# A change to a kernel

A Trainium2 kernel in raw Bass. Each change is traced through the code before it is run; then its result is given, and at the end why.

## The inputs

From the reference program:

~~~python
kernel_name = 'mk_decoder_postln_d1_seqx_r4_4b40fe'
~~~

The reference program's inputs, by name, type and shape:

~~~text
x: float32 [4, 1024, 256]
ctx_1024: float32 [4, 64, 256]
L0_attn_Wq: float32 [256, 256]
L0_attn_bq: float32 [256]
L0_attn_Wk: float32 [256, 256]
L0_attn_bk: float32 [256]
L0_attn_Wv: float32 [256, 256]
L0_attn_bv: float32 [256]
L0_attn_Wo: float32 [256, 256]
L0_attn_bo: float32 [256]
L0_xattn_Wq: float32 [256, 256]
L0_xattn_bq: float32 [256]
L0_xattn_Wkv: float32 [512, 256]
L0_xattn_bkv: float32 [512]
L0_xattn_Wo: float32 [256, 256]
L0_xattn_bo: float32 [256]
L0_ffn_ln1_w: float32 [256]
L0_ffn_ln1_b: float32 [256]
L0_ffn_w_qkv: float32 [256, 768]
L0_ffn_w_proj: float32 [256, 256]
L0_ffn_ln2_w: float32 [256]
L0_ffn_ln2_b: float32 [256]
L0_ffn_gate_w: float32 [256, 8]
L0_ffn_gate_b: float32 [8]
L0_ffn_w1: float32 [8, 256, 1024]
L0_ffn_w2: float32 [8, 1024, 256]
~~~

## The kernel

This version passes the check below. Parts that the changes do not touch are left out, as marked.

~~~python
from contextlib import ExitStack
import numpy as np
import concourse.bass as bass
from concourse import mybir
F32 = mybir.dt.float32
BF16 = mybir.dt.bfloat16
I32 = mybir.dt.int32
U32 = mybir.dt.uint32
ALU = mybir.AluOpType
ACT = mybir.ActivationFunctionType
AX = mybir.AxisListType
ds = bass.ds
B, S, D, H = 4, 1024, 256, 16
DK = D // H
P = 128
TPB = S // P
NT = B * TPB
KT = D // P
# ... lines 19 to 23 left out
class Chain:
    def __init__(self, eng, sem, base=0):
        self.eng, self.sem, self.base, self.n = eng, sem, base, 0
    def link(self, ins):
        self.n += 1
        ins.then_inc(self.sem, 1)
        self.eng.wait_ge(self.sem, self.base + self.n)
def autocorrelation(nc, ctx, t, dram):
    def sb(name, shape, dt=F32):
        return ctx.enter_context(nc.sbuf_tensor("sb_" + name, shape, dt))
    def sem(name):
        return ctx.enter_context(nc.semaphore(name))
    X, ps = t["X"], t["ps"]
# ... lines 37 to 81 left out
    fold_steps, cross_steps, corr_steps, dve_steps, sort_steps = (sem("a_" + n) for n in (
# ... lines 83 to 85 left out
    with nc.Block() as block:
        @block.sync
        def _(sp):
# ... lines 89 to 111 left out
        def _(pool):
# ... lines 113 to 120 left out
        def _(pe):
# ... lines 122 to 134 left out
            def batch(b, last):
                pe.wait_ge(spectrum_T, 6 * (b + 1))
                for f in range(8):
                    r, q = f // 4, f % 4
                    if f < 4 and f % 2 == 0:
                        pe.wait_ge(corr_done, 2 + KT * b - 1 + f // 2)
                    elif f >= 4:
                        pe.wait_ge(qk_copied, 8 * b + f - 3)
                    for k in range(KT):
                        mm = pe.matmul(ps[4 + f % 4][:, :], xfT[:, k, r, q * P:(q + 1) * P], w_qk[:, k, :],
                                       start=(k == 0), stop=(k == KT - 1 and f != 3))
                    if f == 3:
                        mm = pe.matmul(ps[7][:, :], f0[:, :], b_qk[:, :], start=False, stop=True)
                    mm.then_inc(qk_done, 1)
                if not last:
                    forward(b + 1)
                pe.wait_ge(cross_done, b + 2)
                for c in range(KT):
                    cs = slice(c * P, (c + 1) * P)
                    for n, f in enumerate((0, 1, 4, 5)):
                        pe.matmul(ps[4 + 2 * c][:, :], cross[:, f, cs], inv_odd[:, n, :], start=(n == 0), stop=(n == 3))
                    for h in range(2):
                        for n in range(2):
                            mm = pe.matmul(ps[5 + 2 * c][:, h * 256:(h + 1) * 256], cross[:, 2 + h + 4 * n, cs],
                                           inv_even[:, 2 * h + n, :], start=(n == 0), stop=(n == 1))
                    mm.then_inc(inv_done, 1)
# ... lines 161 to 204 left out
        def _(act):
# ... lines 206 to 215 left out
            def batch(b, last):
                act.wait_ge(cross_done, b + 1)
                for f in range(8):
                    act.wait_ge(qk_done, 8 * b + f + 1)
                    act.activation(qk[:, f, :], ps[4 + f % 4][:, :], ACT.Identity).then_inc(qk_copied, 1)
                if not last:
                    turned(b + 1)
# ... lines 223 to 245 left out
        def _(dve):
# ... lines 247 to 255 left out
            def batch(b, last):
# ... lines 257 to 344 left out
def alone(eng, spare):
    eng.sem_inc(spare, 1)
def layer_stats(dve, ch, tiles, stats, mv, spare, count=TPB):
    row_stats(dve, ch, tiles, stats, spare, count)
    moments(dve, ch, stats, mv, spare, count)
# ... lines 350 to 360 left out
def cross_attention(nc, ctx, t, dram):
    def sb(name, shape, dt=F32):
        return ctx.enter_context(nc.sbuf_tensor("sb_b_" + name, shape, dt))
    def sem(name):
        return ctx.enter_context(nc.semaphore("b_" + name))
    X, ps, pz, ident, neg_half = t["X"], t["ps"], t["pz"], t["ident"], t["neg_half"]
# ... lines 367 to 379 left out
    ones_row = sb("ones_row", [1, P])
# ... lines 381 to 383 left out
    GT = 4
    NG = NT // GT
    assert TPB == 2 * GT
    stats = sb("stats", [P, GT, 6])
    mv = sb("mv", [P, GT, 2])
    rstd = sb("rstd", [P, GT])
# ... lines 390 to 397 left out
    yT = sb("yT", [P, 2, KT, P])
    w_in = sem("w_in")
    zeroed, k_done, k_copied, v_done = sem("zeroed"), sem("k_done"), sem("k_copied"), sem("v_done")
    kblk_done, vblk_done = sem("kblk_done"), sem("vblk_done")
    dve_steps = sem("dve_steps")
    spare = t["spare"]
    var_done, rstd_done, x_done, xs_done, bo_added, piece_done, piece_copied = (sem(n) for n in (
        "var_done", "rstd_done", "x_done", "xs_done", "bo_added", "piece_done", "piece_copied"))
    max_done, rec_done = sem("max_done"), sem("rec_done")
    scores, shifted, probs, probsT, probsT_copied, pv, y_done, yT_done, yT_copied, out_done, res_done = (
        sem(n) for n in ("scores", "shifted", "probs", "probsT", "probsT_copied", "pv", "y_done", "yT_done",
                         "yT_copied", "out_done", "res_done"))
    AHEAD = 6
    def need(eng, signal, value):
        if not isinstance(value, int) or value > 0:
            eng.wait_ge(signal, value)
    def over_slots(eng, slot):
        for r in range(TPB):
            slot(0, r)
        with eng.Fori(1, B - 1) as b:
            for r in range(TPB):
                slot(b, r)
        for r in range(TPB):
            slot(B - 1, r)
        for r in range(3):
            slot(B, r)
# ... lines 424 to 433 left out
    loads = [
# ... lines 435 to 445 left out
    with nc.Block() as block:
        @block.sync
        def _(sp):
# ... lines 449 to 451 left out
        def _(pool):
# ... lines 453 to 474 left out
        def _(pe):
# ... lines 476 to 503 left out
            def slot(b, r):
                n, u, v = tile(b, r, 0), tile(b, r, 2), tile(b, r, 3)
                if u is not None:
# ... lines 507 to 509 left out
                    for j in range(HP):
                        tr = pe.transpose(ps[4 + j // 4][:, j % 4 * P:(j % 4 + 1) * P],
                                          pr[:, r % 2, 2 * j:2 * j + 2, :].rearrange("p h c -> p (h c)"), ident[:, :])
                    tr.then_inc(probsT, 1)
                if v is not None:
                    pe.wait_ge(y_done, v + 1)
                    need(pe, res_done, v)
                    for k in range(KT):
                        tr = pe.transpose(ps[7][:, k * P:(k + 1) * P], y[:, (r - 3) % 2, k * P:(k + 1) * P], ident[:, :])
# ... lines 519 to 549 left out
        def _(act):
# ... lines 551 to 569 left out
            def slot(b, r):
                n, u, v = tile(b, r, 0), tile(b, r, 2), tile(b, r, 3)
                if u is not None:
                    act.wait_ge(probsT, u + 1)
                    need(act, pv, u - 1)
                    act.activation(prT[:, r % 2, :, :], pz[:, 4:6, :].rearrange("p q (j n) -> p (q j) n", j=4),
                                   ACT.Identity).then_inc(probsT_copied, 1)
                if v is not None:
                    act.wait_ge(yT_done, v + 1)
                    need(act, out_done, v - 1)
                    act.activation(yT[:, (r - 3) % 2, :, :], ps[7][:, 0:D].rearrange("p (k n) -> p k n", k=KT),
                                   ACT.Identity).then_inc(yT_copied, 1)
                if n is not None:
                    if piece(b, r):
                        take(*piece(b, r))
                    act.wait_ge(shifted, n + 1)
                    act.activation(pr[:, r % 2, :, :], pr[:, r % 2, :, :], ACT.Exp,
                                   scale=float(DK) ** -0.5).then_inc(probs, 1)
# ... lines 588 to 591 left out
        def _(dve):
# ... lines 593 to 599 left out
            def norm(g):
                ch = Chain(dve, dve_steps, 3 * g)
                tiles = X[:, ds(g * GT, GT), :]
# ... lines 603 to 606 left out
                for n in range(GT):
                    tp = dve.tensor_scalar(tiles[:, n, :], tiles[:, n, :], mv[:, n, 0:1], rstd[:, n:n + 1],
                                           ALU.subtract, ALU.mult)
                tp.then_inc(x_done, 1)
            def slot(b, r):
# ... lines 612 to 639 left out
def project_qkv(nc, ctx, t, dram):
    def sb(name, shape, dt=F32):
        return ctx.enter_context(nc.sbuf_tensor("sb_c_" + name, shape, dt))
    def sem(name):
        return ctx.enter_context(nc.semaphore("c_" + name))
    X, ps, pz, ident, neg_half, v_all = t["X"], t["ps"], t["pz"], t["ident"], t["neg_half"], t["v_all"]
# ... lines 646 to 648 left out
    stats = sb("stats", [P, TPB, 6])
    mv = sb("mv", [P, TPB, 2])
    rstd = sb("rstd", [P, TPB])
# ... lines 652 to 655 left out
    w_in, dve_steps = sem("w_in"), sem("dve_steps")
    spare = t["spare"]
    var_done, rstd_done, xs_done, xT_done, xT_copied = (sem(n) for n in (
# ... lines 659 to 661 left out
    stored = [sem("stored0"), sem("stored1")]
    v_done, v_copied = sem("v_done"), sem("v_copied")
    U = 2 * KT
    loads = [(w[:, :, :], dram["w_qkv"].rearrange("(k p) n -> p k n", p=P)),
             (ln_w[:, :], dram["ln1_w"]), (ln_b[:, :], dram["ln1_b"])]
    with nc.Block() as block:
        @block.sync
        def _(sp):
# ... lines 670 to 685 left out
        def _(pool):
# ... lines 687 to 705 left out
        def _(pe):
            pe.wait_ge(w_in, 16 * len(loads))
            with pe.Fori(0, B) as b:
                pe.wait_ge(xs_done, 2 * (b + 1))
                for n in range(TPB):
                    for k in range(KT):
                        tr = pe.transpose(ps[2 * (n // 4) + k][:, n % 4 * P:(n % 4 + 1) * P],
# ... lines 713 to 735 left out
        def _(act):
            act.sem_inc(v_copied, 2)
            act.wait_ge(w_in, 16 * len(loads))
            def middle(b, u):
                act.wait_ge(rest_done, U * b + u + 1)
                act.activation(parts[:, u % 2, 1, :], rest[:, u % 2, :], ACT.Identity).then_inc(mid_done, 1)
            with act.Fori(0, B) as b:
# ... lines 743 to 747 left out
                for u in range(U):
# ... lines 749 to 751 left out
                    act.wait_ge(stored[u % 2], 16 + 48 * (U // 2 * b + u // 2))
                    act.activation(parts[:, u % 2, 0, :], pz[:, 4 + 2 * (u % 2):6 + 2 * (u % 2), :].rearrange("p q n -> p (q n)"),
                                   ACT.Identity, scale=float(DK) ** -0.5 if u < KT else 1.0).then_inc(high_done, 1)
                middle(b, U - 1)
                for u in range(2):
                    act.wait_ge(v_done, 2 * b + u + 1)
                    act.activation(v_all[:, ds(b * H, H), 4 * u:4 * u + 4, :],
                                   pz[:, 4 + 2 * u:6 + 2 * u, :].rearrange("p q (r h d) -> p h (q r) d", r=2, h=H),
                                   ACT.Identity).then_inc(v_copied, 1)
        @block.vector
        def _(dve):
            def first_half(b, r):
                row_stats(dve, Chain(dve, dve_steps, 6 * b + 3 * r), X[:, ds(b * TPB, TPB), :], stats, spare, TPB)
            def second_half(b, r):
                moments(dve, Chain(dve, dve_steps, 6 * b + 3 * r + 1), stats, mv, spare, TPB)
                dve.sem_inc(var_done, 1)
            def norm(b, r):
                tiles = X[:, ds(b * TPB, TPB), :]
                dve.wait_ge(rstd_done, 2 * b + r + 1)
                for n in range(TPB):
                    tp = dve.tensor_scalar((tiles, xs)[r][:, n, :], tiles[:, n, :], mv[:, n, 0:1], rstd[:, n:n + 1],
                                           ALU.subtract, ALU.mult)
                tp.then_inc(xs_done, 1)
                dve.wait_ge(xs_done, 2 * b + r + 1)
            def units(b, last):
# ... lines 777 to 780 left out
                for u in range(U):
                    dve.wait_ge(high_done, U * b + u + 1)
                    dve.wait_ge(low_done, 2 + U * b + u - 1)
                    dve.scalar_tensor_tensor(out=rest[:, u % 2, :],
                                             in0=pz[:, 4 + 2 * (u % 2):6 + 2 * (u % 2), :].rearrange("p q n -> p (q n)"),
                                             scalar=float(DK) ** -0.5 if u < KT else 1.0, in1=parts[:, u % 2, 0, :],
                                             op0=ALU.mult, op1=ALU.subtract).then_inc(rest_done, 1)
# ... lines 788 to 796 left out
def self_attention(nc, ctx, t, dram):
    def sb(name, shape, dt=F32):
        return ctx.enter_context(nc.sbuf_tensor("sb_m_" + name, shape, dt))
    def sem(name):
        return ctx.enter_context(nc.semaphore("m_" + name))
    ps, ident, v_all, y_all = t["ps"], t["ident"], t["v_all"], t["y_all"]
# ... lines 803 to 820 left out
    y_rec, spare = sem("y_rec"), t["spare"]
    scores2, exped, pv, y_copied, yT_done, y_stored, pool_steps = (sem(n) for n in (
# ... lines 823 to 836 left out
    with nc.Block() as block:
        @block.sync
        def _(sp):
            def load(g, i):
                for dst, src, rows in ((q_s, "q_parts", ((0, 3), (0, 2), (0, 1))), (k_s, "k_parts", (0, 1, 2))):
                    at = 0
                    for n, r in zip((3, 2, 1), rows):
                        for j in range(n):
                            part = (r[0] + j) if src == "q_parts" else r
                            sp.dma_start(dst[at:at + DK, i, :], dram[src][part, ds(g * DK, DK), :]).then_inc(q_in[i], 16)
                            at += DK
            load(0, 0)
            def slot(s, par, it, edge):
                if has(s, -1, edge):
                    if not (edge == 0 and s + 1 < NB):
                        sp.wait_ge(scores2, 2 * TPB * (s + 2 - NB))
                    load(s + 1, (par + 1) % NB)
                if has(s, 1, edge):
                    i, _ = turn(par, it, 1)
                    sp.wait_ge(split_done, s)
                    for r in range(3):
                        sp.dma_start(q_s[R + r:R + r + 1, i, :].rearrange("o (t n) -> o t n", t=TPB),
                                     mx_parts[:, (par - 1) % 2, r, :]).then_inc(max_in[i], 16)
# ... lines 860 to 867 left out
        def _(pool):
# ... lines 869 to 871 left out
            def slot(s, par, it, edge):
                if has(s, 2, edge):
                    if not (edge == 0 and s - 4 < 0):
                        pool.wait_ge(pv, TPB * (s - 3))
                    alone(pool, spare)
                    pool.tensor_copy(v_s[:, par % 2, :, 0:DK],
                                     v_all[:, ds(s - 2, 1), :, :].rearrange("p o n d -> p (o n) d")).then_inc(v_in, 1)
                if has(s, 1, edge):
                    c = Chain(pool, pool_steps, (s - 1) * LINKS1)
                    mp = mx_parts[:, (par - 1) % 2, :, :]
                    i, use = turn(par, it, 3)
                    if not (edge == 0 and s < 3):
                        pool.wait_ge(max_in[i], 48 * use)
                    pool.wait_ge(mxT_read, s)
                    alone(pool, spare)
                    c.link(pool.tensor_copy(mp[:, 0, :], mxT[:, :]))
                    c.link(pool.tensor_tensor(mx_rest[:, :], mxT[:, :], mp[:, 0, :], ALU.subtract))
                    alone(pool, spare)
                    c.link(pool.tensor_copy(mp[:, 1, :], mx_rest[:, :]))
                    pool.tensor_tensor(mp[:, 2, :], mx_rest[:, :], mp[:, 1, :], ALU.subtract).then_inc(split_done, 1)
            slots(pool, slot)
        @block.tensor
        def _(pe):
            pe.wait_ge(set_up, 3)
            def free_bank(read, g, par, j, edge):
                n = 2 * TPB * par + j
                if n == 0:
                    need = 2 * TPB * g
                elif n < 3:
                    need = 0
                else:
                    need = 2 * TPB * g + j - 2
                if not isinstance(need, int) or need > 0:
                    pe.wait_ge(read, need)
# ... lines 906 to 915 left out
            def slot(s, par, it, edge):
                one, two, three = has(s, 0, edge), has(s, 2, edge), has(s, 3, edge)
                if one:
                    i, use = turn(par, it, 0)
                    pe.wait_ge(q_in[i], 12 * 16 * use)
                if two:
                    i2, use2 = turn(par, it, 2)
                for k in range(TPB):
                    if one:
                        for h in range(2):
                            j = 2 * k + h
                            bank = free_bank(maxed, s, par, j, edge)
                            pe.matmul(ps[bank][:, :], q_s[0:R, i, k * P:(k + 1) * P],
                                      k_s[0:R, i, h * 512:(h + 1) * 512], start=True, stop=True).then_inc(scores1, 1)
                    if two:
# ... lines 931 to 934 left out
                        for h in range(2):
                            j = 2 * k + h
                            bank = 3 + free_bank(exped, e, par, j, edge)
# ... lines 938 to 940 left out
                    if k < 2:
                        if three:
                            sums(s - 3, (par - 3) % 2, TPB - 2 + k, False)
                    elif two:
                        sums(s - 2, par % 2, k - 2, edge == 0 and s == 2)
                    if k == 1 and has(s, 1, edge):
# ... lines 947 to 949 left out
                        pe.transpose(ps[7][0:TPB, 0:P], neg_mx[:, (par - 1) % 2, :], ident[:, :]).then_inc(mxT_done, 1)
                    if k == 4 and three:
# ... lines 952 to 956 left out
                        for r in range(2):
                            tr = pe.transpose(ps[7][:, r * P:(r + 1) * P], y_raw[:, r * P:(r + 1) * P], ident[:, :])
                        tr.then_inc(yT_done, 1)
            slots(pe, slot)
        @block.scalar
        def _(act):
            def slot(s, par, it, edge):
                two, three = has(s, 2, edge), has(s, 3, edge)
                for k in range(TPB):
                    if two:
                        e = s - 2
                        for h in range(2):
                            j = 2 * k + h
                            act.wait_ge(scores2, 2 * TPB * e + j + 1)
                            if h == 0 and not (edge == 0 and s == 2 and k < 4):
                                act.wait_ge(pv, TPB * e + k - 3)
                            act.activation(pT[:, k % 4, h * 512:(h + 1) * 512], ps[3 + (2 * TPB * par + j) % 3][:, :],
                                           ACT.Exp).then_inc(exped, 1)
                    if k == 2 and has(s, 1, edge):
                        act.wait_ge(mxT_done, s)
                        if not (edge == 0 and s < 2):
                            act.wait_ge(split_done, s - 1)
                        act.activation(mxT[:, :], ps[7][0:TPB, 0:P], ACT.Identity).then_inc(mxT_read, 1)
                    if k == 1 and three:
                        act.wait_ge(pv, TPB * (s - 2))
                        if not (edge == 0 and s == 3):
                            act.wait_ge(yT_done, s - 3)
                        act.activation(y_raw[:, :], ps[6][:, 0:256], ACT.Identity).then_inc(y_copied, 1)
            slots(act, slot)
        @block.vector
        def _(dve):
            dve.memset(k_s[R:R + 3, :, :], 1.0).then_inc(set_up, 1)
            def slot(s, par, it, edge):
                one, three = has(s, 0, edge), has(s, 3, edge)
                for j in range(2 * TPB):
                    if one:
                        dve.wait_ge(scores1, 2 * TPB * s + j + 1)
                        dve.tensor_reduce(mx2[:, par % 2, j // 2, j % 2:j % 2 + 1], ps[(2 * TPB * par + j) % 3][:, :],
                                          AX.X, ALU.max).then_inc(maxed, 1)
                    if j == 0 and has(s, 1, edge):
                        dve.wait_ge(maxed, 2 * TPB * s)
                        dve.tensor_reduce(neg_mx[:, (par - 1) % 2, :], mx2[:, (par - 1) % 2, :, :], AX.X, ALU.max,
                                          negate=True).then_inc(neg_done, 1)
                    yt = ps[7][:, 0:256].rearrange("p (r j d) -> p j r d", r=2, j=4)
                    if j == 10 and three:
                        dve.wait_ge(yT_done, s - 2)
                        dve.reciprocal(rec[:, :].rearrange("p (j r) -> p j r", j=4), yt[:, :, :, DK]).then_inc(y_rec, 1)
                    if j == 11 and three:
                        dve.wait_ge(y_rec, s - 2)
                        dve.tensor_tensor(
                            y_all[:, ds(s - 3, 1), :, :].rearrange("p o (j r) d -> p (o j) r d", j=4), yt[:, :, :, 0:DK],
                            rec[:, :].rearrange("p (j r) -> p j r", j=4).unsqueeze(3).broadcast_to([P, 4, 2, DK]),
                            ALU.mult).then_inc(y_stored, 1)
            slots(dve, slot)
def gate(nc, ctx, t, dram):
    def sb(name, shape, dt=F32):
        return ctx.enter_context(nc.sbuf_tensor("sb_g_" + name, shape, dt))
    def sem(name):
        return ctx.enter_context(nc.semaphore("g_" + name))
# ... lines 1016 to 1044 stand in the diff
            for dst, src in loads:
# ... lines 1046 to 1173 stand in the diff
    def sem(name):
        return ctx.enter_context(nc.semaphore("r_" + name))
    ps, logits, owner, token_from, token_to = (t[n] for n in ("ps", "logits", "owner", "token_from", "token_to"))
    E = dram["gate_w"].shape[1]
    J = dram["slot"].shape[1]
    before = sb("before", [P, P])
    every = sb("every", [P, P])
    prefer = sb("prefer", [P, E])
    starts = sb("starts", [P, NT])
    count = sb("count", [P, P])
    token = sb("token", [P, NT])
    slot_no = sb("slot_no", [P, J])
    best = sb("best", [P, NT])
    hot = sb("hot", [P, NT, E])
    rank = sb("rank", [P, NT])
    ranked = sb("ranked", [P, NT, E])
    total = sb("total", [P, E, NT])
    until = sb("until", [P, E, NT])
    place = sb("place", [P, E, NT])
    wide = sb("wide", [P, E, NT])
    blocks = sb("blocks", [P, E])
    blocks_until = sb("blocks_until", [P, E])
    base = sb("base", [P, E])
    row = sb("row", [P, NT])
    row_i = sb("row_i", [P, NT], I32)
    block_i = sb("block_i", [P, NT], I32)
    in_block_i = sb("in_block_i", [P, NT], I32)
    block_of = sb("block_of", [P, NT])
    in_block = sb("in_block", [P, NT])
    less = sb("less", [P, NT])
    at_block = sb("at_block", [P, NT, J])
    at_place = sb("at_place", [P, NT, P])
    found = sb("found", [P, J])
    nearest = sb("nearest", [P, J])
    reached = sb("reached", [1, J, E])
    owner_f = sb("owner_f", [1, J])
    w_in, ones_set, hot_done, counted, steps, at_done, found_done = (sem(n) for n in (
        "w_in", "ones_set", "hot_done", "counted", "steps", "at_done", "found_done"))
    loads = [(before[:, :], dram["before"]), (prefer[:, :], dram["prefer"]), (starts[:, :], dram["starts"]),
             (count[:, :], dram["count"]), (token[:, :], dram["token"]), (slot_no[:, :], dram["slot"])]
    CH = 8
    with nc.Block() as block:
        @block.sync
        def _(sp):
            for dst, src in loads:
                sp.dma_start(dst, src).then_inc(w_in, 16)
        @block.gpsimd
        def _(pool):
            pool.memset(every[:, :], 1.0).then_inc(ones_set, 1)
        @block.tensor
        def _(pe):
            pe.wait_ge(w_in, 16 * len(loads))
# ... lines 1226 to 1236 left out
        def _(dve):
            dve.wait_ge(w_in, 16 * len(loads))
            ch = Chain(dve, steps)
            def over_e(ap):
                return ap.unsqueeze(2).broadcast_to([P, NT, E])
            ch.link(dve.tensor_reduce(best[:, :], logits[:, :, :], AX.X, ALU.max))
            ch.link(dve.tensor_tensor(hot[:, :, :], logits[:, :, :], over_e(best[:, :]), ALU.is_equal))
            ch.link(dve.tensor_tensor(ranked[:, :, :], hot[:, :, :],
                                      prefer[:, :].unsqueeze(1).broadcast_to([P, NT, E]), ALU.mult))
            ch.link(dve.tensor_reduce(rank[:, :], ranked[:, :, :], AX.X, ALU.max))
# ... lines 1247 to 1251 left out
            for e in range(E):
                sc = dve.tensor_tensor_scan(until[:, e, :], every[:, 0:NT], total[:, e, :], 0.0, ALU.mult, ALU.add)
            ch.link(sc)
            ch.link(dve.tensor_tensor(place[:, :, :], until[:, :, :], total[:, :, :], ALU.subtract))
            ch.link(dve.tensor_tensor(place[:, :, :], place[:, :, :],
                                      ps[0][:, 0:NT * E].rearrange("p (n e) -> p e n", e=E), ALU.add))
            ch.link(dve.tensor_tensor(wide[:, :, :], until[:, :, NT - 1:NT].broadcast_to([P, E, NT]),
                                      starts[:, :].unsqueeze(1).broadcast_to([P, E, NT]), ALU.is_gt))
            ch.link(dve.tensor_reduce(blocks[:, :], wide[:, :, :], AX.X, ALU.add))
            ch.link(dve.tensor_tensor_scan(blocks_until[:, :], every[:, 0:E], blocks[:, :], 0.0, ALU.mult, ALU.add))
            ch.link(dve.tensor_tensor(base[:, :], blocks_until[:, :], blocks[:, :], ALU.subtract))
            ch.link(dve.tensor_scalar(base[:, :], base[:, :], float(P), None, ALU.mult))
            ch.link(dve.tensor_tensor(place[:, :, :], place[:, :, :],
                                      base[:, :].unsqueeze(2).broadcast_to([P, E, NT]), ALU.add))
            ch.link(dve.tensor_tensor(ranked[:, :, :], place[:, :, :].rearrange("p e n -> p n e"), hot[:, :, :], ALU.mult))
            ch.link(dve.tensor_reduce(row[:, :], ranked[:, :, :], AX.X, ALU.add))
# ... lines 1268 to 1272 left out
            ch.link(dve.scalar_tensor_tensor(out=less[:, :], in0=token[:, :], scalar=-float(B * S), in1=row[:, :],
                                             op0=ALU.add, op1=ALU.subtract))
            ch.link(dve.tensor_tensor(at_block[:, :, :], count[:, 0:J].unsqueeze(1).broadcast_to([P, NT, J]),
                                      block_of[:, :].unsqueeze(2).broadcast_to([P, NT, J]), ALU.is_equal))
            dve.tensor_tensor(at_block[:, :, :], at_block[:, :, :],
                              less[:, :].unsqueeze(2).broadcast_to([P, NT, J]), ALU.mult).then_inc(at_done, 1)
# ... lines 1279 to 1284 left out
            ch.link(dve.tensor_reduce(owner_f[:, :], reached[:, :, :], AX.X, ALU.add))
# ... lines 1286 to 1288 left out
            ch.link(dve.scalar_tensor_tensor(out=found[:, :], in0=ps[2][:, 0:J], scalar=float(B * S), in1=slot_no[:, :],
# ... lines 1290 to 1293 left out
def experts(nc, ctx, t, dram):
    def sb(name, shape, dt=F32):
        return ctx.enter_context(nc.sbuf_tensor("sb_e_" + name, shape, dt))
    def sem(name):
        return ctx.enter_context(nc.semaphore("e_" + name))
    ps, pz, ident, owner, w2, w2_in, neg_half, token_from, token_to = (t[n] for n in (
        "ps", "pz", "ident", "owner", "w2", "w2_in", "neg_half", "token_from", "token_to"))
    E, _, HID = dram["w1"].shape
    HT = HID // P
    J = dram["slot"].shape[1]
    W = 3
# ... lines 1305 to 1315 left out
    stats = sb("stats", [P, 6])
    mv = sb("mv", [P, 2])
    rstd = sb("rstd", [P, 1])
    ln_in, dve_steps = sem("ln_in"), sem("dve_steps")
# ... lines 1320 to 1323 left out
    stored = [sem(f"stored{i}") for i in range(W)]
    xT_done, xT_copied, h_done, h_copied, y_done, summed, var_done, rstd_done, normed = (sem(n) for n in (
        "xT_done", "xT_copied", "h_done", "h_copied", "y_done", "summed", "var_done", "rstd_done", "normed"))
    spare = t["spare"]
    with nc.Block() as block:
        @block.sync
        def _(sp):
            sp.dma_start(ln_w[:, :], dram["ln2_w"]).then_inc(ln_in, 16)
            sp.dma_start(ln_b[:, :], dram["ln2_b"]).then_inc(ln_in, 16)
            def load(j, q, first):
# ... lines 1334 to 1336 left out
                sp.dma_start(w1[:, q, :, :], dram["w1"][ds(e, 1), :, :].rearrange("o (k p) n -> p (o k) n", p=P)).then_inc(w1_in[q], 16)
# ... lines 1338 to 1343 left out
        def _(pool):
            def number(which, table, j, it, q, last, count):
# ... lines 1346 to 1348 left out
                pool.tensor_copy(numbers[:, which, q:q + 1], table[:, ds(j, 1)]).then_inc(number_done, 1)
# ... lines 1350 to 1352 left out
            def gather_z(j, it, q, count):
                at = number(0, token_from, j, it, q, z_in, count)
                pool.indirect_dma_start(z[:, q, :], None, dram["z_rows"], at).then_inc(z_in[q], 16)
            def gather_x(j, it, q, count):
                at = number(1, token_from, j, it, q, x_in, count)
                pool.indirect_dma_start(x[:, q, :], None, dram["x_rows"], at).then_inc(x_in[q], 16)
            def scatter(j, it, q, count):
                pool.wait_ge(var_done, j + 1)
                pool.tensor_tensor(rstd[:, :], mv[:, 1:2], neg_half[:, 0:1], ALU.pow).then_inc(rstd_done, 1)
# ... lines 1362 to 1364 left out
                pool.indirect_dma_start(dram["out"], at, y[:, q, :], None).then_inc(stored[q], 16)
# ... lines 1366 to 1385 left out
            for q in range(W):
                pool.wait_ge(stored[q], 16 * (J // W))
        @block.tensor
        def _(pe):
            def turn(j, it, q):
                pe.wait_ge(z_in[q], 16 * (it + 1))
                pe.wait_ge(xT_copied, 2 * j)
                for k in range(KT):
                    tr = pe.transpose(ps[7][:, k * P:(k + 1) * P], z[:, q, k * P:(k + 1) * P], ident[:, :])
                tr.then_inc(xT_done, 1)
# ... lines 1396 to 1431 left out
        def _(act):
# ... lines 1433 to 1440 left out
        def _(dve):
            dve.sem_inc(summed, 1)
            def turned(j, q):
                dve.wait_ge(xT_done, j + 1)
                for k in range(KT):
                    dve.tensor_scalar(xT[:, q, k, :], ps[7][:, k * P:(k + 1) * P], ln_w[:, k:k + 1], ln_b[:, k:k + 1],
                                      ALU.mult, ALU.add).then_inc(xT_copied, 1)
            def result(j, it, q):
                dve.wait_ge(y_done, j + 1)
                dve.wait_ge(x_in[q], 16 * (it + 1))
                dve.tensor_tensor(x[:, q, :], x[:, q, :], ps[6][:, 0:D], ALU.add).then_inc(summed, 1)
                dve.wait_ge(summed, 1 + j + 1)
                alone(dve, spare)
                dve.bn_stats(stats[:, :], x[:, q, :]).then_inc(dve_steps, 1)
                dve.wait_ge(dve_steps, 3 * j + 1)
                alone(dve, spare)
                dve.bn_aggr(mv[:, :], stats[:, :]).then_inc(dve_steps, 1)
# ... lines 1458 to 1479 left out
def decoder(nc, dram, out):
    E = dram["gate_w"].shape[1]
# ... lines 1482 to 1484 left out
    dram["x_rows"] = nc.dram_tensor("x_rows", (B * S, D), F32).ap()
    dram["z_rows"] = nc.dram_tensor("z_rows", (B * S, D), F32).ap()
    with ExitStack() as ctx:
        def sb(name, shape, dt=F32):
            return ctx.enter_context(nc.sbuf_tensor(name, shape, dt))
        t = {}
        pz = ctx.enter_context(nc.psum_tensor("banks", [P, 8, 512], F32))
        t["pz"], t["ps"] = pz, [pz[:, i, :] for i in range(8)]
        t["X"] = sb("X", [P, NT, D])
        t["ident"] = sb("ident_sb", [P, P])
        t["neg_half"] = sb("neg_half", [P, TPB])
        t["spare"] = ctx.enter_context(nc.semaphore("spare"))
        ident_in = ctx.enter_context(nc.semaphore("ident_in"))
        with nc.Block() as block:
            @block.sync
            def _(sp):
# ... lines 1501 to 1503 left out
            def _(dve):
# ... lines 1505 to 1508 left out
        with ExitStack() as attention:
            t["y_all"] = attention.enter_context(nc.sbuf_tensor("y_all", [P, B * H, TPB, DK], F32))
            with ExitStack() as own:
                t["v_all"] = own.enter_context(nc.sbuf_tensor("v_all", [P, B * H, TPB, DK], F32))
# ... lines 1513 to 1517 left out
            t["w2"] = attention.enter_context(nc.sbuf_tensor("w2", [P, E, HT, D], F32))
            t["w2_in"] = attention.enter_context(nc.semaphore("w2_in"))
            t["logits"] = attention.enter_context(nc.sbuf_tensor("logits", [P, NT, E], F32))
            t["token_from"] = attention.enter_context(nc.sbuf_tensor("token_from", [P, J], U32))
            t["token_to"] = attention.enter_context(nc.sbuf_tensor("token_to", [P, J], U32))
            t["owner"] = attention.enter_context(nc.sbuf_tensor("owner", [1, J], I32))
# ... lines 1524 to 1545 left out
def kernel(**inputs):
# ... lines 1547 to 1553 left out
    E = f["L0_ffn_gate_w"].shape[1]
# ... lines 1555 to 1586 left out
    given, dram = {}, {}
    for name, a in arrays.items():
        given[f"in_{name}"] = a
        dram[name] = nc.dram_tensor(f"in_{name}", a.shape, mybir.dt.from_np(a.dtype), kind="ExternalInput").ap()
# ... lines 1591 to 1594 left out
~~~

## The check

Each version is built for the chip and then run in the instruction-level simulator with its race detector on. The run must end, and the outputs must be finite and agree with the reference within bounds. A version can fail by a data race, a semaphore race, a deadlock, NaN or inf, wrong values, a read of memory that it has not written, or a refusal by the build. The simulator fills memory that was never written with NaN and refuses most reads of bytes that still belong to an earlier tile.

## Change 1, to the kernel above

~~~diff
--- before.py
+++ after.py
@@ -1016,29 +1016,48 @@
     X, ps, pz, ident, neg_half, y_all, logits = (t[n] for n in (
         "X", "ps", "pz", "ident", "neg_half", "y_all", "logits"))
     E = dram["gate_w"].shape[1]
+    GT = 4
+    NG = NT // GT
+    assert TPB == 2 * GT
     w = sb("w", [P, KT, D])
     w_gate = sb("w_gate", [P, KT, E])
     b_gate = sb("b_gate", [1, E])
     ln_w = sb("ln_w", [P, KT])
     ln_b = sb("ln_b", [P, KT])
     ones_row = sb("ones_row", [1, P])
-    stats = sb("stats", [P, TPB, 6])
-    mv = sb("mv", [P, TPB, 2])
-    rstd = sb("rstd", [P, TPB])
-    ys = sb("ys", [P, TPB, D])
-    x3 = sb("x3", [P, TPB, D])
-    yT = sb("yT", [P, KT, S])
-    zs = sb("zs", [P, TPB, D])
-    zT = sb("zT", [P, KT, S])
+    stats = sb("stats", [P, GT, 6])
+    mv = sb("mv", [P, GT, 2])
+    rstd = sb("rstd", [P, GT])
+    ys = sb("ys", [P, 2, GT, D])
+    yT = sb("yT", [P, 2, KT, GT * P])
+    x3 = sb("x3", [P, 2, GT, D])
+    zs = sb("zs", [P, 2, GT, D])
+    zT = sb("zT", [P, 2, KT, GT * P])
     w_in, dve_steps, ready, stored = sem("w_in"), sem("dve_steps"), sem("ready"), sem("stored")
-    ys_done, yT_done, yT_copied, out_done, res_done = (sem(n) for n in (
-        "ys_done", "yT_done", "yT_copied", "out_done", "res_done"))
-    spare, x3_added = t["spare"], sem("x3_added")
+    ys_done, yT_done, yT_copied, out_done, res_done, x3_added = (sem(n) for n in (
+        "ys_done", "yT_done", "yT_copied", "out_done", "res_done", "x3_added"))
+    spare = t["spare"]
     var_done, rstd_done, zs_done, z_stored, zT_done, zT_copied, logits_done, logits_copied = (sem(n) for n in (
         "var_done", "rstd_done", "zs_done", "z_stored", "zT_done", "zT_copied", "logits_done", "logits_copied"))
     loads = [(w[:, :, :], dram["w_proj"].rearrange("(k p) n -> p k n", p=P)),
              (w_gate[:, :, :], dram["gate_w"].rearrange("(k p) n -> p k n", p=P)),
              (b_gate[:, :], dram["gate_b"]), (ln_w[:, :], dram["ln2_w"]), (ln_b[:, :], dram["ln2_b"])]
+    def need(eng, signal, value):
+        if not isinstance(value, int) or value > 0:
+            eng.wait_ge(signal, value)
+    def over_slots(eng, slot):
+        for i in range(4):
+            slot(i // 2, i % 2)
+        with eng.Fori(2, NG // 2) as it:
+            for q in range(2):
+                slot(it, q)
+        for i in range(NG, NG + 3):
+            slot(i // 2, i % 2)
+    def group(it, q, lag):
+        g = it * 2 + q - lag
+        if isinstance(g, int) and not 0 <= g < NG:
+            return None
+        return g, (q - lag) % 2, it + (q - lag) // 2
     with nc.Block() as block:
         @block.sync
         def _(sp):
@@ -1046,128 +1065,122 @@
                 sp.dma_start(dst, src).then_inc(w_in, 16)
             for e in range(E):
                 sp.dma_start(t["w2"][:, e, :, :], dram["w2"][e].rearrange("(k p) n -> p k n", p=P)).then_inc(t["w2_in"], 16)
-            sp.sem_inc(z_stored, 16)
-            with sp.Fori(0, B) as b:
-                x_rows, z_rows = (dram[n][ds(b * S, S), :].rearrange("(n p) d -> p n d", p=P) for n in ("x_rows", "z_rows"))
-                sp.wait_ge(zs_done, b + 1)
-                sp.dma_start(z_rows, zs[:, :, :]).then_inc(z_stored, 16)
-                sp.wait_ge(x3_added, 1 + b + 1)
-                sp.dma_start(x_rows, X[:, ds(b * TPB, TPB), :]).then_inc(stored, 16)
-            sp.wait_ge(z_stored, 16 + 16 * B)
-            sp.wait_ge(stored, 16 * B)
+            with sp.Fori(0, NG // 2) as it:
+                for q in range(2):
+                    g = it * 2 + q
+                    x_rows, z_rows = (dram[n][ds(g * GT * P, GT * P), :].rearrange("(n p) d -> p n d", p=P)
+                                      for n in ("x_rows", "z_rows"))
+                    sp.wait_ge(zs_done, g + 1)
+                    sp.dma_start(z_rows, zs[:, q, :, :]).then_inc(z_stored, 16)
+                    sp.wait_ge(x3_added, g + 1)
+                    sp.dma_start(x_rows, X[:, ds(g * GT, GT), :]).then_inc(stored, 16)
+            sp.wait_ge(z_stored, 16 * NG)
+            sp.wait_ge(stored, 16 * NG)
         @block.gpsimd
         def _(pool):
             pool.memset(ones_row[:, :], 1.0).then_inc(ready, 1)
-            pool.sem_inc(x3_added, 1)
-            def gather_heads(b):
-                pool.wait_ge(yT_done, 1 + 2 * b)
-                alone(pool, spare)
-                pool.tensor_copy(ys[:, :, :].rearrange("p n (h d) -> p h n d", h=H), y_all[:, ds(b * H, H), :, :]).then_inc(ys_done, 1)
-            def batch(b, more):
-                pool.wait_ge(var_done, b + 1)
-                pool.tensor_tensor(rstd[:, :], mv[:, :, 1], neg_half[:, :], ALU.pow).then_inc(rstd_done, 1)
-                if more:
-                    gather_heads(b + 2)
-                pool.wait_ge(zs_done, b + 1)
-                alone(pool, spare)
-                pool.tensor_tensor(X[:, ds(b * TPB, TPB), :], X[:, ds(b * TPB, TPB), :], x3[:, :, :], ALU.add).then_inc(x3_added, 1)
-            gather_heads(0)
-            gather_heads(1)
-            with pool.Fori(0, B - 2) as b:
-                batch(b, True)
-            batch(B - 2, False)
-            batch(B - 1, False)
+            def slot(it, q):
+                if group(it, q, 1):
+                    g, par, _ = group(it, q, 1)
+                    need(pool, zs_done, g)
+                    pool.wait_ge(var_done, g + 1)
+                    pool.tensor_tensor(rstd[:, :], mv[:, :, 1], neg_half[:, 0:GT], ALU.pow).then_inc(rstd_done, 1)
+                    rows = X[:, ds(g * GT, GT), :]
+                    pool.tensor_tensor(rows, rows, x3[:, par, :, :], ALU.add).then_inc(x3_added, 1)
+            over_slots(pool, slot)
         @block.tensor
         def _(pe):
-            pe.sem_inc(yT_done, 1)
-            pe.sem_inc(zT_done, 1)
-            def project(b):
-                pe.wait_ge(ys_done, b + 1)
-                if not isinstance(b, int):
-                    pe.wait_ge(logits_copied, b)
-                for n in range(TPB):
-                    for k in range(KT):
-                        tr = pe.transpose(ps[2 * (n // 4) + k][:, n % 4 * P:(n % 4 + 1) * P],
-                                          ys[:, n, k * P:(k + 1) * P], ident[:, :])
-                    if n % 4 == 3:
-                        tr.then_inc(yT_done, 1)
-                pe.wait_ge(yT_copied, 2 * (b + 1))
-                for n in range(TPB):
-                    if n == 0:
-                        pe.wait_ge(res_done, 1 + TPB // 2 * b)
-                    for k in range(KT):
-                        mm = pe.matmul(ps[4 + n // 2][:, n % 2 * D:(n % 2 + 1) * D], yT[:, k, n * P:(n + 1) * P],
-                                       w[:, k, :], start=(k == 0), stop=(k == KT - 1))
-                    if n % 2 == 1:
-                        mm.then_inc(out_done, 1)
-            def score(b):
-                pe.wait_ge(zs_done, b + 1)
-                pe.wait_ge(logits_copied, 1 + b)
-                for n in range(TPB):
-                    for k in range(KT):
-                        tr = pe.transpose(ps[2 * (n // 4) + k][:, n % 4 * P:(n % 4 + 1) * P],
-                                          zs[:, n, k * P:(k + 1) * P], ident[:, :])
-                    if n % 4 == 3:
-                        tr.then_inc(zT_done, 1)
-                pe.wait_ge(zT_copied, 1 + 4 * (b + 1))
-                for n in range(TPB):
-                    pe.matmul(ps[0][:, n * E:(n + 1) * E], ones_row[:, :], b_gate[:, :], start=True, stop=False)
-                    for k in range(KT):
-                        mm = pe.matmul(ps[0][:, n * E:(n + 1) * E], zT[:, k, n * P:(n + 1) * P], w_gate[:, k, :],
-                                       start=False, stop=(k == KT - 1))
-                mm.then_inc(logits_done, 1)
-            pe.wait_ge(w_in, 16 * len(loads))
-            pe.wait_ge(ready, 1)
-            project(0)
-            with pe.Fori(0, B - 1) as b:
-                project(b + 1)
-                score(b)
-            score(B - 1)
+            def slot(it, q):
+                if group(it, q, 3):
+                    g, par, _ = group(it, q, 3)
+                    if isinstance(g, int) and g == 0:
+                        pe.wait_ge(ready, 1)
+                    pe.wait_ge(zT_copied, 2 * g + 2)
+                    need(pe, logits_copied, g)
+                    for n in range(GT):
+                        pe.matmul(ps[6][:, n * E:(n + 1) * E], ones_row[:, :], b_gate[:, :], start=True, stop=False)
+                        for k in range(KT):
+                            mm = pe.matmul(ps[6][:, n * E:(n + 1) * E], zT[:, par, k, n * P:(n + 1) * P], w_gate[:, k, :],
+                                           start=False, stop=(k == KT - 1))
+                    mm.then_inc(logits_done, 1)
+                if group(it, q, 1):
+                    g, par, _ = group(it, q, 1)
+                    if isinstance(g, int) and g == 0:
+                        pe.wait_ge(w_in, 16 * len(loads))
+                    pe.wait_ge(yT_copied, g + 1)
+                    for n in range(GT):
+                        if n % 2 == 0:
+                            need(pe, res_done, 2 * g - 1 + n // 2 if not isinstance(g, int) or g > 0 else 0)
+                        for k in range(KT):
+                            mm = pe.matmul(ps[2 + n // 2][:, n % 2 * D:(n % 2 + 1) * D], yT[:, par, k, n * P:(n + 1) * P],
+                                           w[:, k, :], start=(k == 0), stop=(k == KT - 1))
+                        if n % 2 == 1:
+                            mm.then_inc(out_done, 1)
+                if group(it, q, 2):
+                    g, par, _ = group(it, q, 2)
+                    pe.wait_ge(zs_done, g + 1)
+                    need(pe, zT_copied, 2 * g)
+                    for n in range(GT):
+                        for k in range(KT):
+                            tr = pe.transpose(ps[4 + k][:, n * P:(n + 1) * P], zs[:, par, n, k * P:(k + 1) * P], ident[:, :])
+                    tr.then_inc(zT_done, 1)
+                if group(it, q, 0):
+                    g, par, _ = group(it, q, 0)
+                    pe.wait_ge(ys_done, g + 1)
+                    need(pe, yT_copied, g)
+                    for n in range(GT):
+                        for k in range(KT):
+                            tr = pe.transpose(ps[k][:, n * P:(n + 1) * P], ys[:, par, n, k * P:(k + 1) * P], ident[:, :])
+                    tr.then_inc(yT_done, 1)
+            over_slots(pe, slot)
         @block.scalar
         def _(act):
-            def first(b):
-                for h in range(2):
-                    act.wait_ge(yT_done, 1 + 2 * b + h + 1)
-                    act.activation(yT[:, :, h * 512:(h + 1) * 512], pz[:, 2 * h:2 * h + 2, :], ACT.Identity).then_inc(yT_copied, 1)
-            def second(b):
-                for h in range(2):
-                    act.wait_ge(zT_done, 1 + 2 * b + h + 1)
+            def slot(it, q):
+                if group(it, q, 0):
+                    _, par, b = group(it, q, 0)
+                    act.activation(ys[:, par, :, :].rearrange("p n (h d) -> p h n d", h=H),
+                                   y_all[:, ds(b * H, H), par * GT:(par + 1) * GT, :], ACT.Identity).then_inc(ys_done, 1)
+                if group(it, q, 3):
+                    g, par, _ = group(it, q, 3)
+                    act.wait_ge(logits_done, g + 1)
+                    act.activation(logits[:, ds(g * GT, GT), :], ps[6][:, 0:GT * E].rearrange("p (n e) -> p n e", n=GT),
+                                   ACT.Identity).then_inc(logits_copied, 1)
+                if group(it, q, 2):
+                    g, par, _ = group(it, q, 2)
+                    if isinstance(g, int) and g == 0:
+                        act.wait_ge(w_in, 16 * len(loads))
+                    act.wait_ge(zT_done, g + 1)
                     for k in range(KT):
-                        act.activation(zT[:, k, h * 512:(h + 1) * 512], ps[2 * h + k][:, :], ACT.Identity,
+                        act.activation(zT[:, par, k, :], ps[4 + k][:, :], ACT.Identity,
                                        bias=ln_b[:, k:k + 1], scale=ln_w[:, k:k + 1]).then_inc(zT_copied, 1)
-                act.wait_ge(logits_done, b + 1)
-                act.activation(logits[:, ds(b * TPB, TPB), :], ps[0][:, 0:TPB * E].rearrange("p (n e) -> p n e", n=TPB),
-                               ACT.Identity).then_inc(logits_copied, 1)
-            act.wait_ge(w_in, 16 * len(loads))
-            act.sem_inc(zT_copied, 1)
-            act.sem_inc(logits_copied, 1)
-            first(0)
-            with act.Fori(0, B - 1) as b:
-                first(b + 1)
-                second(b)
-            second(B - 1)
+                if group(it, q, 0):
+                    g, par, _ = group(it, q, 0)
+                    act.wait_ge(yT_done, g + 1)
+                    need(act, out_done, 2 * g - 2)
+                    act.activation(yT[:, par, :, :], pz[:, 0:2, :], ACT.Identity).then_inc(yT_copied, 1)
+            over_slots(act, slot)
         @block.vector
         def _(dve):
-            dve.sem_inc(res_done, 1)
-            with dve.Fori(0, B) as b:
-                ch = Chain(dve, dve_steps, b * 3)
-                tiles = X[:, ds(b * TPB, TPB), :]
-                for n in range(TPB // 2):
-                    dve.wait_ge(out_done, TPB // 2 * b + n + 1)
-                    if n == 0:
-                        dve.wait_ge(x3_added, 1 + b)
-                    dve.tensor_tensor(x3[:, 2 * n:2 * n + 2, :], tiles[:, 2 * n:2 * n + 2, :],
-                                      ps[4 + n][:, :].rearrange("p (r d) -> p r d", r=2), ALU.add).then_inc(res_done, 1)
-                dve.wait_ge(res_done, 1 + TPB // 2 * (b + 1))
-                layer_stats(dve, ch, x3, stats, mv, spare)
-                dve.sem_inc(var_done, 1)
-                dve.wait_ge(rstd_done, b + 1)
-                dve.wait_ge(z_stored, 16 + 16 * b)
-                dve.wait_ge(zT_done, 1 + 2 * b)
-                for n in range(TPB):
-                    tp = dve.tensor_scalar(zs[:, n, :], x3[:, n, :], mv[:, n, 0:1], rstd[:, n:n + 1],
-                                           ALU.subtract, ALU.mult)
-                tp.then_inc(zs_done, 1)
+            def slot(it, q):
+                if group(it, q, 1):
+                    g, par, _ = group(it, q, 1)
+                    need(dve, x3_added, g - 1)
+                    rows = X[:, ds(g * GT, GT), :]
+                    for j in range(2):
+                        dve.wait_ge(out_done, 2 * g + j + 1)
+                        dve.tensor_tensor(x3[:, par, 2 * j:2 * j + 2, :], rows[:, 2 * j:2 * j + 2, :],
+                                          ps[2 + j][:, :].rearrange("p (r d) -> p r d", r=2), ALU.add).then_inc(res_done, 1)
+                    dve.wait_ge(res_done, 2 * g + 2)
+                    layer_stats(dve, Chain(dve, dve_steps, 3 * g), x3[:, par, :, :], stats, mv, spare, GT)
+                    dve.sem_inc(var_done, 1)
+                    need(dve, z_stored, 16 * (g - 1))
+                    need(dve, zT_done, g - 1)
+                    dve.wait_ge(rstd_done, g + 1)
+                    for n in range(GT):
+                        tp = dve.tensor_scalar(zs[:, par, n, :], x3[:, par, n, :], mv[:, n, 0:1], rstd[:, n:n + 1],
+                                               ALU.subtract, ALU.mult)
+                    tp.then_inc(zs_done, 1)
+            over_slots(dve, slot)
 def route(nc, ctx, t, dram):
     def sb(name, shape, dt=F32):
         return ctx.enter_context(nc.sbuf_tensor("sb_r_" + name, shape, dt))
~~~

### Trace

1. Hunks in order.
 - Allocation: GT=4, NG=8. `stats`, `mv`, `rstd` shrink to GT rows. `ys`, `yT`, `x3`, `zs`, `zT` become two half-batch slots. The one-off `sem_inc` credits go. Helpers `need`, `over_slots` and `group` are added.
 - sync: z and x rows are stored per group of 4 tiles; `z_stored`, `stored`.
 - gpsimd: the head gather leaves; rstd and the X add are now per group.
 - tensor: four lagged stages on banks 0-1, 2-3, 4-5 and 6.
 - scalar: head gather, logits copy, zT copy, yT copy.
 - vector: x3, stats and zs per group.

2. Loops. `over_slots` gives i=0..3, then `Fori(2, 4)` gives i=4..7, then i=8,9,10. `Fori` takes an exclusive end, as `eng.Fori(1, B - 1)` followed by `slot(B - 1, r)` shows. With lag 3, i=3 gives g=0, i=4 gives g=1 and i=10 gives g=7. In the loop, g runs from 1 to 7 over all lags, so no guard is missed. `par=(q-lag)%2` equals g mod 2, and the third value equals g//2. For i=5, lag 3: it=2, q=1, g=2, par 0, batch 1. All hold.

3. Space. Each of the five large buffers was 8 KiB per partition (8·256·4 or 2·1024·4) and is now 2·4·256·4 or 2·2·512·4, again 8 KiB. Growth is nil.

4. ACT gather: `ys[:, par]` is written with no wait in its own slot. Does it overwrite rows that PE still transposes? At i=2 it overwrites the rows of group 0. ACT's slot 1 ended after `yT_done >= 2`, so transpose 0 is complete. Slot 7 follows a wait for 7, covering group 5. The source `y_all[:, ds(b * H, H), par * GT:(par + 1) * GT, :]` comes from an earlier block and its shape is 16x4x16, matching the view of `ys`.

5. Banks 0-1 and `yT`. PE transposes g after `yT_copied >= g`, so the previous copy has been read. Four blocks of 128 fill 512 columns. ACT writes `yT[par]` after `out_done >= 2g-2`, meaning matmuls g-2 have finished. PE reads it after `yT_copied >= g+1`.

6. Banks 2-3. For g=0 there is no wait. For g=1, n=0 waits for `res_done` 1 and n=2 for 2; for g=7 the values are 13 and 14. Each is the DVE read of that same bank in g-1. DVE reads after `out_done` 2g+1 and 2g+2. The two column halves of a bank run one after the other, so a start flag clearing bits of a finished half loses nothing, as the Trainium skill's PSUM page describes.

7. Banks 4-5 and 6. Transposes of `zs` wait for `zT_copied >= 2g`, and ACT copies after `zT_done >= g+1`. Could `zT[par]` be overwritten while gate matmul g-2 reads it? In ACT slot i the lag-3 stage waited for `logits_done >= i-2`, while lag 2 needs only i-3. Closed. Bank 6 waits for `logits_copied >= g`. The `ones_row` operand is covered by `ready`, and `b_gate` by the `w_in` wait PE made at i=1.

8. Is there a wait cycle? At slot i, ACT gathers ys i first. PE then needs `zT_copied` 2i-4 (ACT slot i-1), `yT_copied` i (ACT slot i-1), `zs_done` i-1 (DVE slot i-1) and `ys_done` i+1. DVE at slot i needs `out_done` from PE's lag-1 stage in slot i and `zT_done` i-2, raised in PE slot i-1. Pool needs `zs_done` i-1 and `var_done` i. At i=0,1,2 all values are available, and at i=8..10 only the tails run. Totals are 8 for `zs_done`, 16 for `zT_copied`, 8 for `logits_done`. No cycle.

9. `x3`, `rstd` and `mv`. DVE rewrites `x3[par]` after `x3_added >= g-1`, so Pool's add for g-2 is over. Pool rewrites `rstd` after `zs_done >= g`, after norm g-1. DVE rewrites `mv` having waited for `rstd_done >= g` in the previous group. Pool writes X rows after `var_done >= g+1`, which follows DVE's read of them. `Chain(dve, dve_steps, 3 * g)` matches three links, the same base used with four tiles in `cross_attention`.

10. `zs` against its store. DVE writes `zs[:, par]` after `need(dve, z_stored, 16 * (g - 1))`, meant as stores 0..g-2 complete. Which increments can be in flight at that wait? For g=2 the wait is 16. SP issues store 0 after `zs_done >= 1`, waits only for `x3_added >= 1`, issues the X store, waits `zs_done >= 2` and issues store 1. DVE has already raised `zs_done` to 2 in group 1, where `need` was 0 and skipped. So stores 0 and 1 may both be in flight with the same semaphore when DVE waits for 16.

11. Does anything order store 1 behind store 0? SP never waits for `z_stored` before its end. `x3_added` and `zs_done` come from Pool and DVE, neither of which had waited for store 0 by then. For g=5 the wait is 64; the wait in group 4 was 48, proving stores 0-2 only, so stores 3 and 4 can overlap. At g=7 the value 96 can be met with stores 5 and 6 mixed. The Trainium skill's DMA page says completions are not FIFO per issuing engine and that two DMAs in flight sharing a semaphore can pass such a wait early; it asks for one semaphore per in-flight slot.

12. Was the removed form different? Before, DVE waited for `16 + 16 * b` ahead of every zs write, so store b-1 had landed before store b could be issued: one in flight. `stored` also has several in flight, but only its full total of 128 is awaited, which no mixture can fake. The surrounding kernel keeps a semaphore per slot where slots turn: `stored[u % 2]`, `q_in[i]`, `max_in[i]`. Only `z_stored` has a partial wait with two stores outstanding.

13. Weighing: shapes, banks, on-chip handshakes and slot order close. The open place is the `z_stored` wait from g=2 onward, where increments of store g-1 can meet a threshold meant for store g-2. It would also leave the zs rewrite unordered with the read of store g-2, but the ambiguous wait is met first. The forecast is a semaphore race; the remaining doubt is whether the detector treats stores of one queue as ordered.

Verdict before the run: it fails with a semaphore race (chance of passing: 13 in 100).

### Result

The version failed with a semaphore race.

~~~text
SemaphoreRace: DVE (I-6974) waits for semaphore $225 g_z_stored >= 16, which can be met by SP (I-6395) (incremented it to 16) and also by SP (I-6415) (incremented it to 32): on hardware the wait may pass after either.
~~~

## Trying a fix

Steps 10 and 11 found this fault. For group 2, `need(dve, z_stored, 16 * (g - 1))` is the DVE wait for 16; SP (I-6395) and SP (I-6415) are likely stores 0 and 1. Each `zs` slot needs its own semaphore; `stored` awaits only its total.

~~~diff
--- before.py
+++ after.py
@@ -1038,6 +1038,7 @@
         "ys_done", "yT_done", "yT_copied", "out_done", "res_done", "x3_added"))
     spare = t["spare"]
-    var_done, rstd_done, zs_done, z_stored, zT_done, zT_copied, logits_done, logits_copied = (sem(n) for n in (
-        "var_done", "rstd_done", "zs_done", "z_stored", "zT_done", "zT_copied", "logits_done", "logits_copied"))
+    z_stored = [sem("z_stored0"), sem("z_stored1")]
+    var_done, rstd_done, zs_done, zT_done, zT_copied, logits_done, logits_copied = (sem(n) for n in (
+        "var_done", "rstd_done", "zs_done", "zT_done", "zT_copied", "logits_done", "logits_copied"))
     loads = [(w[:, :, :], dram["w_proj"].rearrange("(k p) n -> p k n", p=P)),
              (w_gate[:, :, :], dram["gate_w"].rearrange("(k p) n -> p k n", p=P)),
@@ -1072,8 +1073,9 @@
                                       for n in ("x_rows", "z_rows"))
                     sp.wait_ge(zs_done, g + 1)
-                    sp.dma_start(z_rows, zs[:, q, :, :]).then_inc(z_stored, 16)
+                    sp.dma_start(z_rows, zs[:, q, :, :]).then_inc(z_stored[q], 16)
                     sp.wait_ge(x3_added, g + 1)
                     sp.dma_start(x_rows, X[:, ds(g * GT, GT), :]).then_inc(stored, 16)
-            sp.wait_ge(z_stored, 16 * NG)
+            for q in range(2):
+                sp.wait_ge(z_stored[q], 16 * (NG // 2))
             sp.wait_ge(stored, 16 * NG)
         @block.gpsimd
@@ -1164,5 +1166,5 @@
             def slot(it, q):
                 if group(it, q, 1):
-                    g, par, _ = group(it, q, 1)
+                    g, par, u = group(it, q, 1)
                     need(dve, x3_added, g - 1)
                     rows = X[:, ds(g * GT, GT), :]
@@ -1174,5 +1176,5 @@
                     layer_stats(dve, Chain(dve, dve_steps, 3 * g), x3[:, par, :, :], stats, mv, spare, GT)
                     dve.sem_inc(var_done, 1)
-                    need(dve, z_stored, 16 * (g - 1))
+                    need(dve, z_stored[par], 16 * u)
                     need(dve, zT_done, g - 1)
                     dve.wait_ge(rstd_done, g + 1)
~~~

Before group g rewrites `zs[:, par]`, `16 * u` with u = g // 2 counts exactly the earlier stores of that slot. The next store on that semaphore follows `zs_done >= g + 1`, hence this wait, so it cannot race. Groups 0 and 1 skip it, and both final totals are 64. One semaphore more should fit. The first race may have hidden another fault, but the remaining handshakes recount correctly. Chance of passing: 87 in 100.

The patched version passed the check.

The run confirms that one semaphore per `zs` slot, counted with `16 * u`, removes the race and that one semaphore more fits; no other fault showed in the simulator, and the patched version was not run on a chip. The patch cures the fault and gives up no overlap: stores of the two slots may still be in flight together. `stored` needs no mending, since its one wait is for the full total. No run tested the final waits of 64 alone.

## Why change 1 failed

The deciding rule is in the Trainium skill's DMA page: completion is not FIFO per issuing engine, so two DMAs in flight on one semaphore can meet a partial wait with mixed increments. The old `16 + 16 * b` wait before each `zs` write kept one z store in flight.

A chip could be harmed (not run): DVE may overwrite `zs[:, 0]` while store 0 still reads it, putting wrong rows in `z_rows`.

The trace in hindsight. Steps 10 and 11 decided it, and step 12 correctly found the protection of the old form.

Step 11 is false in "the wait in group 4 was 48, proving stores 0-2 only". Store 3 can already be in flight at that wait, so the semaphore can be on its way to 64, and 48 does not prove that stores 0-2 landed.

The failing run settles the doubt in step 13: for this wait the detector does not treat the increments of these two stores of one queue as ordered. The patched version bears out the closed steps in the simulator only.

To carry over. When a buffer gains a second slot and the reuse wait drops one transfer behind, count which DMAs on that semaphore can be in flight at each partial wait. If one that the wait does not count can be in flight together with one that it does count, give each slot its own semaphore and use count, or order the uncounted DMA after the wait or after the counted increments.
